# A change to a kernel

A Trainium2 kernel in raw Bass. Each change is traced through the code before it is run; then its result is given, and at the end why.

## The kernel

This version passes the check below. Parts that the changes do not touch are left out, as marked.

~~~python
from contextlib import ExitStack
from math import exp
import concourse.bass as bass
from concourse import mybir
import numpy as np
F32 = mybir.dt.float32
BF16 = mybir.dt.bfloat16
I32 = mybir.dt.int32
U8 = mybir.dt.uint8
ALU = mybir.AluOpType
ACT = mybir.ActivationFunctionType
AX_X = mybir.AxisListType.X
P = 128
B, S, D = 8, 512, 256
TB = S // P
NT = B * TB
KD = D // P
# ... lines 18 to 25 left out
STAGES = ["L0_xattn", "L0_ffn", "L1_xattn", "L1_ffn", "L2_xattn", "L2_ffn", "L3_xattn", "L3_ffn"]
# ... lines 27 to 37 left out
def shape_constants():
# ... lines 39 to 42 left out
    half = np.arange(2)
    for name, scale in (("of_head8", 64 ** -0.5), ("of_head4", 0.25)):
        out[name] = ((row[:, None] // HD) == half[None, :]).astype(f) * f(scale)
# ... lines 46 to 65 left out
    out["expert"] = np.broadcast_to(np.arange(8, dtype=f)[None, :], (P, 8)).copy()
    out["before"] = (q[:, None] < q[None, :]).astype(f)
    out["ones"] = np.ones((P, P), f)
    out["batch_slot"] = np.broadcast_to((q[:NT] // TB * 256).astype(f)[None, :], (P, NT)).copy()
    out["token"] = (np.arange(TB)[None, :] * P + p[:, None]).astype(f)
    out["region"] = np.broadcast_to((np.arange(NE) * (B * S + P)).astype(f)[None, :], (P, NE)).copy()
    out["slot_start"] = np.broadcast_to(P * np.arange(MOE_TILES, dtype=f)[None, :], (P, MOE_TILES)).copy()
    return out
ROTARY = ("cos_q", "sin_q", "cos_k", "sin_k")
OF_A_STAGE = ROTARY + ("earlier", "of_head8", "of_head4", "minus_max", "sums", "sums_of_tile")
# ... lines 76 to 113 left out
    def mark(self, ins):
        ins.then_inc(self.sem, 1)
        self.k += 1
# ... lines 117 to 126 left out
def flamingo_kernel(nc, T, out, stages):
    ctx = ExitStack()
    with ctx:
# ... lines 130 to 165 left out
        PS = ctx.enter_context(nc.psum_tensor("PS", [P, 8, 512], F32))
# ... lines 167 to 177 left out
        x_updated = sem("x_updated")
# ... lines 179 to 186 left out
        for k, name in enumerate(stages):
# ... lines 188 to 192 left out
            half = STAGES.index(name) % 2
            s.w = Carver(mem, half * W_N, (half + 1) * W_N)
            s.a = Carver(mem, 2 * W_N, 2 * W_N + A_N)
            s.mem = mem
            s.x_before = NT * k
# ... lines 198 to 215 left out
        def dve_layernorm(dve, order, s, i, last_read=None):
# ... lines 217 to 247 left out
        def stage_start(eng, s):
            if s.entered:
                return
            if not s.handed:
                eng.wait_ge(x_updated, s.x_before)
# ... lines 253 to 275 left out
        env.LN_MARKS, env.PS, env.act_copy_xnT, env.const = LN_MARKS, PS, act_copy_xnT, const
# ... lines 277 to 280 left out
        env.x_updated, env.xn, env.xnT, env.zeros_ready = x_updated, xn, xnT, zeros_ready
# ... lines 282 to 291 left out
        def _(sp):
            for k, s in enumerate(plans):
                if k > 0:
                    sp.wait_ge(x_updated, NT * k)
# ... lines 296 to 335 left out
        def _(act):
# ... lines 337 to 340 left out
            act.dma_start(tg[:, 0:4], T["g_xattn"].rearrange("(a n) -> a n", a=1).broadcast_to([P, 4])).then_inc(gates_loaded, 16)
            act.dma_start(tg[:, 4:8], T["g_ffn"].rearrange("(a n) -> a n", a=1).broadcast_to([P, 4])).then_inc(gates_loaded, 16)
# ... lines 343 to 377 left out
def plan_xattn(s, T, sem, small):
# ... lines 379 to 390 left out
    if s.rope:
        s.rotary = {n: take(w) for n, w in zip(ROTARY, (S, S, SC, SC))}
        s.first_loads += [(s.rotary[n], T["table_" + n]) for n in ("cos_k", "sin_k")]
    if s.masked:
        s.mask, s.mask_of_key = take(B * SC), take(B)
        mask = T["mask_L0" if s.rope else "mask_L1"].rearrange("a (b s) -> a b s", s=SC)
        s.mask_u8 = s.mask[:, 0:B * SC // 4].bitcast(U8)
        s.mask_of_key_u8 = s.mask_of_key[:, 0:B // 4].bitcast(U8)
        s.first_loads.append((s.mask_u8 if s.rope else s.mask, mask.rearrange("a b s -> a (b s)").broadcast_to([P, B * SC])))
        s.first_loads.append((s.mask_of_key_u8 if s.rope else s.mask_of_key, T["mask_of_key_L0" if s.rope else "mask_of_key_L1"]))
    s.loads += [weight(s.wq, "wq"), (s.bq, n["bq"])]
    if s.rope:
        s.loads += [(s.rotary[n], T["table_" + n]) for n in ("cos_q", "sin_q")]
    s.loads += [weight(s.wv, "wv"), (s.bv, T[f"{s.name}_bv"].broadcast_to([P, D])),
                (minus_max, T["table_minus_max"]),
                (s.sums, T["table_sums"]),
                (s.sums_of_tile.rearrange("p t n -> p (t n)"), T["table_sums_of_tile"]), weight(s.wo, "wo"), (s.bo, T[f"{s.name}_bo"].broadcast_to([P, D]))]
    s.kT = take(KD, B * SC)
    s.vbd = take(B, D)
    s.max = take(G, 2 * KD * TB)
    s.max_rest = take(G, 2 * KD * TB)
    s.max_parts = take(S // 2).bitcast(BF16)
    s.maxT = take(S).bitcast(BF16).rearrange("p (b n) -> p b n", b=2)
    take = s.a.take
    s.kbd = take(B, KD, P)
    s.qT = take(3, KD, S)
    s.gbo = take(D)
    s.mean_var, s.var_eps, s.rstd = take(NT, 2), take(NT), take(NT)
    s.probsT = take(KD, 4, S)
    s.o = take(2, KD, S)
    s.recip, s.recip_few = take(S), s.w.take(P)
    s.recip_end = s.a.at
    if L == "L1":
        s.a.at = s.previous.back_end
    if s.masked:
        s.keep = take(B * SC)
        s.bias_of_key = take(B)
        s.mask_row = take(B * SC // 2).bitcast(BF16)
        s.ones_row = take(P // 2).bitcast(BF16)
    if s.rope:
        s.raw, s.rot2 = take(KD, S), take(KD, S)
    s.handed = s.previous if L != "L0" else None
    s.stats_in_turn = {0: (2,), 1: (3, 4), 2: (5, 6, 7)} if L == "L3" else {0: (2, 3, 4), 1: (5, 6), 2: (7,)}
# ... lines 434 to 440 stand in the diff
    s.turns = B + 4 if s.front else B + 2
    s.units = plan_units(s, T, sem, small) if L == "L0" else None
    s.recips = T["recips"]
    s.sync_program = units_sync if s.units else recips_sync
    s.pe, s.act, s.dve, s.pool = xattn_pe, xattn_act, xattn_dve, xattn_pool
def turn_of(s, n):
    return n < B, 0 <= n - 1 < B, 0 <= n - 2 < B, s.front and 0 <= n - 3 < B, s.front and 0 <= n - 4 < B
def wait_for(eng, sem, value):
    if not (isinstance(value, int) and value <= 0):
        eng.wait_ge(sem, value)
def all_turns(eng, turn, order=None, marks=0):
    turn(0, 0, first=True)
    with eng.Fori(0, (B - 2) // 2) as j:
        if order is not None:
            order.turn(j, 2 * marks)
        turn(2 * j + 1, 1)
        turn(2 * j + 2, 0)
    if order is not None:
        order.end((B - 2) // 2)
    turn(B - 1, 1, ahead=False)
    turn(B, 0, ahead=False, drain=True)
BANK_O, BANK_DEN, BANK_M = 4, 5, 6
def routing_bank(b):
    return 0 if b >= B - 2 else BANK_M
def logits_bank(b):
    return 2 if b >= B - 2 else BANK_M
def max_part(s, part):
    n = 2 * KD * TB
    return s.max_parts.rearrange("p (g n) -> p g n", g=G)[:, :, part * n:(part + 1) * n]
def split_max(eng, order, s, b):
    eng.wait_ge(s.sems["max_ready"], 2 * (b + 1))
    order.mark(eng.tensor_copy(max_part(s, 0), s.max))
    order.settle()
    order.mark(eng.tensor_tensor(s.max_rest, s.max, max_part(s, 0), ALU.subtract))
    order.settle()
    order.mark(eng.tensor_copy(max_part(s, 1), s.max_rest))
    order.settle()
    eng.tensor_tensor(max_part(s, 2), s.max_rest, max_part(s, 1), ALU.subtract).then_inc(s.sems["max_split"], 1)
def spread_recips(sp, s, b, f):
# ... lines 480 to 485 left out
    sp.dma_start(s.recip, few.broadcast_to([NH // KD, HD, S])).then_inc(s.sems["recip_spread"], 16)
def fetch_partners(sp, s, b):
    sp.wait_ge(s.sems["q_ready"], KD * (b + 1))
    for even in range(2):
        sp.dma_start(s.rot2[even:P:2], s.raw[1 - even:P:2]).then_inc(s.sems["partners"], 16)
# ... lines 491 to 502 left out
def xattn_pe(pe, e, s):
    PS, nc = e.PS, e.nc
    pe.wait_ge(s.keys_loaded, 16 * len(s.first_loads))
    for f in range(KD):
# ... lines 507 to 509 left out
        last.then_inc(s.sems["k_psum"], 1)
# ... lines 511 to 513 left out
    if s.rope:
        pe.wait_ge(s.sems["k_ready"], KD)
        for f in range(KD):
            nc.tensor.matmul(PS[:, f, :], e.const("swap"), s.kT[:, f, :], start=True, stop=True)\
                .then_inc(s.sems["swap_psum"], 1)
    def token_values(p):
        wait_for(pe, s.sems["v_ready"], 2 * (p - 1))
# ... lines 521 to 524 left out
        last.then_inc(s.sems["v_psum"], 1)
# ... lines 526 to 531 left out
    def query(b, f):
# ... lines 533 to 536 left out
        last.then_inc(s.sems["q_psum"], 1)
    def first_partners(f):
        pe.wait_ge(s.sems["q_ready"], f + 1)
        nc.tensor.matmul(PS[:, BANK_M + f, :], e.const("swap"), s.raw[:, f, :], start=True, stop=True)\
            .then_inc(s.sems["swap_psum"], 1)
    def scores(b, f):
        if f == 0:
            pe.wait_ge(s.sems["q_roped"] if s.rope else s.sems["q_ready"], b + 1 if s.rope else KD * (b + 1))
# ... lines 545 to 547 left out
        qT = s.qT[:, b % 3, f, :]
        if s.masked:
            for g in range(G):
                row = s.mask_row[g * GR:g * GR + 1, :].rearrange("a (o b s) -> a o b s", o=1, s=SC)[:, :, s.of_turn[b]:s.of_turn[b] + 1, :]
                nc.tensor.matmul(PS[:, g, :], s.ones_row[g * GR:g * GR + 1, :],
                                 row.rearrange("a o b s -> a (o b) s").broadcast_to([1, HH, SC]), start=True, stop=False)
        for t in range(TB):
            for g in range(G):
                r = slice(g * GR, (g + 1) * GR)
                out = PS[:, g, :].rearrange("p (h t k) -> p h t k", h=2, t=TB)[:, :, t, :]
                last = nc.tensor.matmul(out, qT[r, t * P:(t + 1) * P], s.kbd[r, s.of_turn[b], f, :].rearrange("p (h k) -> p h k", h=2),
                                        start=not s.masked, stop=not s.masked or t == TB - 1)
        last.then_inc(s.sems["scores"], 1)
    def turn_max(b):
        pe.wait_ge(s.sems["max_split"], b + 1)
        if b == 0:
            pe.wait_ge(s.sems["v_ready"], B)
# ... lines 565 to 571 left out
    def scores_of_keys(b, f, after):
        pe.wait_ge(s.sems["maxT_ready"], b + 1)
        pe.wait_ge(s.sems["max_ready"], after)
        for g in range(G):
            r = slice(g * GR, (g + 1) * GR)
            nc.tensor.matmul(PS[:, g, :], s.kbd[r, s.of_turn[b], f, :], s.qT[r, b % 3, f, :], start=True, stop=False)
# ... lines 578 to 581 left out
    def values(b, f):
        if b == 0 and f == 0:
            pe.wait_ge(s.sems["v_ready"], B)
# ... lines 585 to 641 left out
        nc.tensor.matmul(out, e.const("before"), m.picked[:, TB * NE:(2 * TB + 1) * NE], start=True, stop=False)
# ... lines 643 to 651 left out
    pe.wait_ge(s.sems["keys"], 1)
    for n in range(B + 1 if s.front else s.turns):
        now, before, old, route, place = turn_of(s, n)
# ... lines 655 to 670 left out
        if n + 1 < B:
            if s.rope and n == 0:
                pe.wait_ge(s.sems["swap_read"], KD)
            else:
                pe.wait_ge(s.sems["q_ready"], KD * (n + 1))
            wait_for(pe, e.x_updated, s.x_before + TB * (n - 2) if n > 2 else 0)
# ... lines 677 to 691 left out
        def banks_free():
            if n + 1 < B:
                pe.wait_ge(s.sems["q_ready"], KD * (n + 2))
            else:
                wait_for(pe, e.x_updated, s.x_before + TB * min(n - 2, B) if n > 2 else 0)
# ... lines 697 to 719 left out
    if s.front:
        values(B - 1, 1)
        denominators(B - 1, 1)
        pe.wait_ge(e.x_updated, s.x_before + TB * (B - 1))
# ... lines 724 to 736 left out
def plan_units(s, T, sem, small):
    u = Names()
    u.token = s.w.take(D)
    s.loads.append((u.token, T["L0_ffn_q_routing_token"].broadcast_to([P, D])))
# ... lines 741 to 743 left out
    u.rnorm, u.scale, u.norm, u.shift, u.raw, u.dots = (c.take(NT) for _ in range(6))
# ... lines 745 to 747 left out
    u.sems = {n: sem(f"{s.name}_unit_{n}") for n in ("summed", "mean", "squared", "scaled", "ready", "product", "dot", "dots")}
# ... lines 749 to 764 left out
def sum_of_products(act, e, u, b):
    for t in range(TB):
        act.wait_ge(u.sems["product"], b + 1)
        tile = u.unit[:, b % 2, t, :]
        e.nc.scalar.activation(tile, tile, ACT.Copy, accum_out=u.raw[:, b * TB + t:b * TB + t + 1]).then_inc(u.sems["dot"], 1)
def product(pool, e, u, b):
    pool.wait_ge(u.stored[b % 2], 16 * (b // 2 + 1))
    tiles = u.unit[:, b % 2, :, :]
    e.nc.gpsimd.tensor_tensor(tiles, tiles, u.token.rearrange("p (o d) -> p o d", o=1).broadcast_to([P, TB, D]), ALU.mult)\
        .then_inc(u.sems["product"], 1)
def dots(pool, e, u, b):
    c = slice(b * TB, (b + 1) * TB)
    pool.wait_ge(u.sems["dot"], TB * (b + 1))
    e.nc.gpsimd.tensor_tensor(u.dots[:, c], u.raw[:, c], u.norm[:, c], ALU.mult).then_inc(u.sems["dots"], 1)
def xattn_act(act, order, e, s):
    PS, nc = e.PS, e.nc
# ... lines 781 to 784 left out
    for f in range(KD):
        act.wait_ge(s.sems["k_psum"], f + 1)
        nc.scalar.activation(s.kT[:, f, :], PS[:, s.k_bank + f, :], ACT.Identity, bias=s.bk[:, f:f + 1]).then_inc(s.sems["k_ready"], 1)
    def copy_xnT(b, k):
        act.wait_ge(s.xnT_psum, KD * b + k + 1)
        wait_for(act, s.sems["q_psum"], KD * b)
        nc.scalar.activation(e.xnT[:, k, :], PS[:, BANK_M + k, :], ACT.Copy).then_inc(s.xnT_ready, 1)
    def query(b, f):
        act.wait_ge(s.sems["q_psum"], KD * b + f + 1)
        if s.rope:
            wait_for(act, s.sems["q_roped"], b)
        nc.scalar.activation(s.raw[:, f, :] if s.rope else s.qT[:, b % 3, f, :], PS[:, BANK_M + f, :], ACT.Identity,
                             bias=s.bq[:, f:f + 1]).then_inc(s.sems["q_ready"], 1)
# ... lines 798 to 853 left out
    def unit_sums(b):
        act.wait_ge(e.x_updated, s.x_before + TB * (b + 1))
# ... lines 856 to 883 left out
    act.wait_ge(s.sems["keys"], 1)
    for n in range(B + 1 if s.front else s.turns):
        now, before, old, route, place = turn_of(s, n)
# ... lines 887 to 893 left out
        if handed and n == 1:
            act.wait_ge(e.x_updated, s.x_before)
# ... lines 896 to 900 left out
        if s.act_loads and 2 <= n < 6:
            act.wait_ge(e.x_updated, s.x_before)
# ... lines 903 to 942 left out
def xattn_dve(dve, order, e, s):
    PS = e.PS
    handed = s.handed if s.front else None
    def stats(b):
        if s.k == 0:
            dve.wait_ge(e.x_loaded[min(b, 2)], 16 * (B - 2) if b >= 2 else 16)
        if handed:
            dve.wait_ge(e.x_updated, s.x_before - NT + TB * (b + 1))
# ... lines 951 to 977 left out
    if s.masked:
        big = 3e38 if s.rope else 998244352.0
        order.mark(dve.tensor_scalar(s.mask_row, s.keep, 1.0, big, ALU.subtract, ALU.mult))
        order.mark(dve.tensor_scalar(s.bias_of_key, s.bias_of_key, 1.0, big, ALU.subtract, ALU.mult))
    if not s.front:
        apply(0)
    dve.wait_ge(s.sems["k_ready"], KD)
    if s.rope:
        cos = s.rotary["cos_k"].rearrange("p (o s) -> p o s", o=1).broadcast_to([P, B, SC])
        sin = s.rotary["sin_k"].rearrange("p (o s) -> p o s", o=1).broadcast_to([P, B, SC])
        for f in range(KD):
            dve.wait_ge(s.sems["swap_psum"], f + 1)
            order.mark(dve.tensor_tensor(s.probsT[:, 0, f, :].rearrange("p (b s) -> p b s", s=SC),
                                         PS[:, f, :].rearrange("p (b s) -> p b s", s=SC), sin, ALU.mult))
            kf = s.kT[:, f, :].rearrange("p (b s) -> p b s", s=SC)
            order.mark(dve.tensor_tensor(kf, kf, cos, ALU.mult))
        order.settle()
        order.mark(dve.tensor_tensor(s.kT, s.kT, s.probsT[:, 0, 0:KD, :], ALU.add))
    elif s.masked:
        for f in range(KD):
            order.mark(dve.tensor_tensor(s.kT[:, f, :], s.kT[:, f, :], s.keep, ALU.mult))
    order.settle()
    for f in range(KD):
        for h in range(2):
            order.mark(dve.tensor_scalar(s.kbd[:, :, f, h * SC:(h + 1) * SC], s.kT[:, f, :].rearrange("p (b s) -> p b s", s=SC),
                                         s.of_head[:, h:h + 1], None, ALU.mult))
    order.settle()
    dve.sem_inc(s.sems["keys"], 1)
    def place_values(p):
        dve.wait_ge(s.sems["v_psum"], p + 1)
        dve.wait_ge(s.sems["zeroed"], 2)
        src = PS[:, BANK_O + p % 2, :].rearrange("p (b j e d) -> p b j e d", b=2, e=2, d=HD)
        dst = s.vbd[:, 2 * p:2 * p + 2, :].rearrange("p b (j e d) -> p b j e d", e=2, d=HD)
        bv = s.bv.rearrange("p (o j e d) -> p o j e d", o=1, e=2, d=HD)
        for h in range(2):
            r = slice(h * SC, (h + 1) * SC)
            dve.tensor_tensor(dst[r, :, :, h, :], src[r, :, :, h, :], bv[r, :, :, h, :].broadcast_to([SC, 2, HH, HD]), ALU.add)\
                .then_inc(s.sems["v_ready"], 1)
# ... lines 1016 to 1024 stand in the diff
            dve.wait_ge(s.sems["swap_read"], KD)
        else:
# ... lines 1027 to 1032 stand in the diff
        dve.wait_ge(s.sems["scores"], 2 * b + f + 1)
        wait_for(dve, s.sems["maxT_psum"], b)
        dve.tensor_reduce(s.max[:, :, 8 * f:8 * f + 8],
                          PS[:, 0:G, :].rearrange("p g (a k) -> p g a k", k=SC), AX_X, ALU.max).then_inc(s.sems["max_ready"], 1)
    def reciprocals(b, f):
        dve.wait_ge(s.sems["den_psum"], KD * b + f + 1)
        if b == B - 1:
            dve.wait_ge(s.sems["o_ready"], KD * b + f)
            dve.reciprocal(s.recip, PS[:, BANK_DEN, :]).then_inc(s.sems["recip_ready"], 1)
        else:
            wait_for(dve, s.sems["recip_stored"], 16 * (KD * b + f))
            dve.reciprocal(s.recip_few, PS[:, BANK_DEN, 0:P]).then_inc(s.sems["recip_ready"], 1)
    def normalise(b, f):
        dve.wait_ge(s.sems["o_copied"], KD * b + f + 1)
        if b == B - 1:
            dve.wait_ge(s.sems["recip_ready"], KD * b + f + 1)
        else:
            dve.wait_ge(s.sems["recip_spread"], 16 * (KD * b + f + 1))
        o = s.o[:, b % 2, f, :]
        dve.tensor_tensor(o, o, s.recip, ALU.mult).then_inc(s.sems["o_ready"], 1)
    def add_out(b):
        dve.wait_ge(s.sems["biased"], b + 1)
        for t in range(TB):
            dve.wait_ge(s.sems["y_psum"], 2 * b + t // 2 + 1)
            tile = e.x_all[:, s.of_turn[b] * TB + t, :]
            dve.scalar_tensor_tensor(tile, PS[:, BANK_M + 1 - t // 2, (t % 2) * D:(t % 2 + 1) * D], s.gate, tile, ALU.mult, ALU.add)\
                .then_inc(e.x_updated, 1)
    m = s.front
    if m:
        order.mark(dve.memset(m.picked, 0.0))
        order.mark(dve.memset(m.pairs, 0.0))
        order.mark(dve.tensor_scalar(m.minus_gate, s.gate_out, -1.0, None, ALU.mult))
        order.mark(dve.memset(m.summed, 0.0))
        order.mark(dve.tensor_copy(m.next, e.const("region")))
        order.mark(dve.tensor_scalar(m.region_end, e.const("region"), float(RE), None, ALU.add))
    def place_rows(b):
        ranks = m.ranks[:, b % 2, :]
        dve.wait_ge(m.sems["ranks_ready"], b + 1)
        order.mark(dve.tensor_tensor(m.pos.rearrange("p (t n) -> p t n", n=NE), ranks[:, 0:TB * NE].rearrange("p (t n) -> p t n", n=NE),
                                     m.next.rearrange("p (o n) -> p o n", o=1).broadcast_to([P, TB, NE]), ALU.add))
        order.settle()
        order.mark(dve.tensor_tensor(m.placed, m.pick, m.pos.rearrange("p (o n) -> p o n", o=1).broadcast_to([P, 2, TB * NE]), ALU.mult))
# ... lines 1075 to 1091 left out
    def pick_experts(b):
# ... lines 1093 to 1104 left out
        order.mark(dve.tensor_tensor(
            m.pick.rearrange("p c (t n) -> p (c t) n", n=NE),
            e.const("expert").rearrange("p (o n) -> p o n", o=1).broadcast_to([P, 2 * TB, NE]),
            m.index_f[:, b % 2, :, :].rearrange("p c t -> p (c t)").rearrange("p (a o) -> p a o", o=1).broadcast_to([P, 2 * TB, NE]),
# ... lines 1109 to 1117 left out
    def norm_stats(b):
        dve.wait_ge(e.x_updated, s.x_before + TB * (b + 1))
# ... lines 1120 to 1148 left out
    dve.tensor_scalar(s.gbo, s.bo, s.gate, None, ALU.mult).then_inc(s.sems["setup"], 1)
    dve.wait_ge(s.sems["zeroed"], 2)
# ... lines 1151 to 1154 left out
    for n in range(B + 1 if s.front else s.turns):
        now, before, old, route, place = turn_of(s, n)
# ... lines 1157 to 1185 left out
        if now:
            if n == 0:
                dve.wait_ge(s.sems["zeroed"], 1)
# ... lines 1189 to 1199 left out
        if s.handed and not handed and n == 1:
            add_back(dve, e, s.handed, B - 1)
            dve.wait_ge(s.handed.sems["merged"], TB * B)
            dve.sem_inc(e.x_updated, NT)
# ... lines 1204 to 1233 left out
def xattn_pool(pool, order, e, s):
# ... lines 1235 to 1248 left out
    nc.gpsimd.memset(s.max_parts, 0.0).then_inc(s.sems["zeroed"], 1)
    nc.gpsimd.memset(s.vbd, 0.0).then_inc(s.sems["zeroed"], 1)
    if handed:
        xn_scales(0)
        for b in range(2, 5):
            tail_sum_on_pool(pool, e, handed, b)
    xn_scales(1)
    if handed:
        for b in range(5, B):
            tail_sum_on_pool(pool, e, handed, b)
    if s.handed and not handed:
        gather_back(pool, e, s.handed, B - 1)
    pool.wait_ge(s.sems["setup"], 1)
    def add_bias(b):
        pool.wait_ge(s.ln_ready, TB * (b + 1))
        tiles = e.x_all[:, s.of_turn[b] * TB:(s.of_turn[b] + 1) * TB, :]
        nc.gpsimd.tensor_tensor(tiles, tiles, s.gbo.rearrange("p (o d) -> p o d", o=1).broadcast_to([P, TB, D]),
                                ALU.add).then_inc(s.sems["biased"], 1)
    def step(ins):
        order.mark(ins)
        order.settle()
    def norm_powers(b):
        pool.wait_ge(m.sems["norm_var"], b + 1)
        wait_for(pool, m.sems["residual"], TB * (b - 1))
        nc.gpsimd.tensor_tensor(m.rstd[:, b % 2, :, :].rearrange("p c t -> p (c t)"), m.var.rearrange("p c t -> p (c t)"),
                                m.minus_half, ALU.pow).then_inc(m.sems["norm_rstd"], 1)
    def row_ends(b):
        y, par = m.y_rows[b % Y_BUFS], b % 2
        pool.wait_ge(m.sems["share_ready"], b + 1)
        pool.wait_ge(m.sems["y_ready"], TB * (b + 1))
        step(nc.gpsimd.tensor_scalar(m.weight, m.share[:, par, :], s.gate_out, None, ALU.mult))
        order.mark(nc.gpsimd.tensor_scalar(y[:, :, D].bitcast(I32), e.const("token"), float(b * S), None, ALU.add))
        order.mark(nc.gpsimd.tensor_copy(y[:, :, D + 1], m.index_f[:, par, 0, :]))
        step(nc.gpsimd.tensor_tensor(y[:, :, D + 2], m.ratio[:, par, :], m.weight, ALU.mult))
        step(nc.gpsimd.tensor_tensor(y[:, :, D + 3], m.weight, y[:, :, D + 2], ALU.subtract))
        pool.sem_inc(m.sems["meta_ready"], 1)
    def scatter(b, first, end):
        if b == 0 and first == 0:
            pool.wait_ge(m.filled, 16 * (NE + 1))
        pool.wait_ge(m.sems["slots"], b + 1)
        pool.wait_ge(m.sems["meta_ready"], b + 1)
        for i in range(first, end):
# ... lines 1291 to 1296 stand in the diff
        pool.wait_ge(u.sems["summed"], TB * (b + 1))
        nc.gpsimd.tensor_scalar(u.minus_mean[:, c], u.sum[:, c], -1.0 / D, None, ALU.mult).then_inc(u.sems["mean"], 1)
    def unit_scales(b):
        c = slice(b * TB, (b + 1) * TB)
        pool.wait_ge(u.sems["squared"], TB * (b + 1))
        step(nc.gpsimd.tensor_scalar(u.n2[:, c], u.ssq[:, c], 1.0 / D, LN_EPS, ALU.mult, ALU.add))
        step(nc.gpsimd.tensor_tensor(u.rstd[:, c], u.n2[:, c], e.minus_half[:], ALU.pow))
        step(nc.gpsimd.tensor_tensor(u.n2[:, c], u.rstd[:, c], u.rstd[:, c], ALU.mult))
        step(nc.gpsimd.tensor_tensor(u.n2[:, c], u.n2[:, c], u.ssq[:, c], ALU.mult))
        step(nc.gpsimd.tensor_scalar(u.n2[:, c], u.n2[:, c], 1e-24, None, ALU.max))
        step(nc.gpsimd.tensor_tensor(u.rnorm[:, c], u.n2[:, c], e.minus_half[:], ALU.pow))
        step(nc.gpsimd.tensor_tensor(u.scale[:, c], u.rstd[:, c], u.rnorm[:, c], ALU.mult))
        step(nc.gpsimd.tensor_tensor(u.norm[:, c], u.n2[:, c], u.rnorm[:, c], ALU.mult))
        nc.gpsimd.tensor_tensor(u.shift[:, c], u.minus_mean[:, c], u.scale[:, c], ALU.mult).then_inc(u.sems["scaled"], 1)
    def fold_gamma(w):
        c = s.next
        pool.wait_ge(c.weights_loaded, 16 * len(c.loads))
        for k in range(KD):
            g = c.gamma[w][:, k:k + 1]
            for matrix, times in ((c.wk, D ** 0.5), (c.wv, D ** 0.5), (c.wq, D ** 0.5 * CD ** -0.5)):
                nc.gpsimd.tensor_scalar(matrix[w][:, k, :], matrix[w][:, k, :], g, times, ALU.mult, ALU.mult)\
                    .then_inc(c.sems["setup"], 1)
    if u:
        add_bias(0)
        for n in range(B + 2):
            for b in s.stats_in_turn.get(n, ()):
# ... lines 1323 to 1328 stand in the diff
                fold_gamma(n)
            if n == B + 1:
                unit_scales(n - 3)
            if 0 <= n - 4:
                product(pool, e, u, n - 4)
            if n == B:
                dots(pool, e, u, n - 4)
            if 0 <= n - 3 < EARLY_UNITS and n != B + 1:
                unit_scales(n - 3)
            if 0 <= n - 4 < EARLY_UNITS - 2 and n != B:
                dots(pool, e, u, n - 4)
        return
    if not m:
        add_bias(0)
        for n in range(B):
            for b in s.stats_in_turn.get(n, ()):
                xn_scales(b)
            if n + 1 < B:
                add_bias(n + 1)
        return
    order.mark(nc.gpsimd.memset(m.minus_half, -0.5))
    order.settle()
    add_bias(0)
    for n in range(B + 1 if s.front else s.turns):
        now, before, old, route, place = turn_of(s, n)
        if place:
            row_ends(n - 4)
        for b in s.stats_in_turn.get(n, ()):
            xn_scales(b)
        if n + 1 < B:
            add_bias(n + 1)
        if route:
            norm_powers(n - 3)
        if place:
            if now:
                pool.wait_ge(s.sems["scores"], 2 * n + 2)
            scatter(n - 4, 0, 3)
            if before:
                pool.wait_ge(s.sems["shifted_psum"], 2 * n)
# ... lines 1368 to 1378 left out
def plan_ffn1(s, T, sem, small):
# ... lines 1380 to 1385 left out
    s.loads += [(s.q1, n["q1"].rearrange("p (k n) -> p k n", k=KD)),
                (s.sc1.rearrange("p k n -> p (k n)"), n["sc1"].broadcast_to([P, KD * FF])),
                (s.q2, n["q2"].rearrange("p (k n) -> p k n", k=KF)),
                (s.sc2.rearrange("p k n -> p (k n)"), n["sc2"].broadcast_to([P, KF * D])),
                (s.b1, n["b1"]), (s.gamma, n["gamma"]), (s.beta, n["beta"]), (s.b2, n["b2"].broadcast_to([P, D]))]
# ... lines 1391 to 1395 left out
    s.hn, s.gb2, s.half_gate = take(TB, D), take(D), take(1)
    s.sems = {n: sem(f"{s.name}_{n}") for n in (
        "setup", "var2_ready", "rstd2_ready", "hn_ready", "up_psum", "y_ready", "down_psum", "residual", "added")}
    s.handed = s.previous
    s.pe, s.act, s.dve, s.pool = ffn1_pe, ffn1_act, ffn1_dve, ffn1_pool
def ffn1_front_pe(pe, e, s, i):
    e.pe_transpose_xn(pe, s, i, src=s.hn, ready=s.sems["hn_ready"])
def ffn1_up(pe, e, s, i, n):
    if n == 0:
        pe.wait_ge(s.xnT_ready, KD * (i + 1))
    if n >= 2:
        pe.wait_ge(s.sems["y_ready"], KF * i + n - 1)
    for k in range(KD):
        last = e.nc.tensor.matmul(e.PS[:, 2 + n % 2, :], s.w1[:, k, n * P:(n + 1) * P], s.hT[:, k, :],
                                  start=k == 0, stop=k == KD - 1)
    last.then_inc(s.sems["up_psum"], 1)
def ffn1_pe(pe, e, s):
    PS, nc = e.PS, e.nc
    x = s.next
    def up(i, n):
        if i > 0:
            ffn1_up(pe, e, s, i, n)
    def down(i, t):
        wait_for(pe, s.sems["added"], TB * i + t - 1)
        for n in range(KF):
            if t == 0 and n >= KF - 2:
                pe.wait_ge(s.sems["y_ready"], KF * i + n + 1)
            last = nc.tensor.matmul(PS[:, 6 + t % 2, 0:D], s.yT[:, n, t * P:(t + 1) * P], s.w2[:, n, :],
                                    start=n == 0, stop=n == KF - 1)
        last.then_inc(s.sems["down_psum"], 1)
    for i in range(B):
        for n in range(4):
            up(i, n)
        if i > 0:
            xattn2_turn_rows(pe, e, x, i - 1)
        for n in range(4, 6):
            up(i, n)
        if i > 0:
# ... lines 1434 to 1456 stand in the diff
        if i + 1 < B:
            ffn1_front_pe(pe, e, s, i + 1)
        else:
            e.pe_transpose_xn(pe, x.next, 0)
        down(i, 3)
def ffn1_act(act, order, e, s):
    PS, nc = e.PS, e.nc
    x = s.next
    act.wait_ge(s.weights_loaded, 16 * len(s.loads))
    def front(i):
        for k in range(KD):
            act.wait_ge(s.xnT_psum, KD * i + k + 1)
            nc.scalar.activation(s.hT[:, k, :], PS[:, k, :], ACT.Identity, bias=s.beta[:, k:k + 1],
                                 scale=s.gamma[:, k:k + 1]).then_inc(s.xnT_ready, 1)
    def silu(i, n):
        act.wait_ge(s.sems["up_psum"], KF * i + n + 1)
        if n == 0:
            wait_for(act, s.sems["down_psum"], TB * i)
        nc.scalar.activation(s.yT[:, n, :], PS[:, 2 + n % 2, :], ACT.Silu, bias=s.b1[:, n:n + 1]).then_inc(s.sems["y_ready"], 1)
    front(0)
    for i in range(B):
        for n in range(4):
            silu(i, n)
        if i > 0:
            xattn2_copy_rows(act, e, x, i - 1)
        for n in range(4, KF):
            silu(i, n)
        if i == 0:
            xattn2_copy_keys(act, e, x)
        else:
            xattn2_exponentials(act, e, x, i - 1)
            xattn2_copy_probs(act, e, x, i - 1)
        if i + 1 < B:
            front(i + 1)
        else:
            e.act_copy_xnT(act, x.next, 0)
def ffn1_weights(dve, order, e, s, w):
    if w == 0:
# ... lines 1495 to 1497 left out
    else:
        order.mark(dve.scalar_tensor_tensor(s.w2, s.q2, 128.0, s.sc2, ALU.subtract, ALU.mult))
        order.settle()
        dve.tensor_scalar(s.gb2, s.b2, s.half_gate, None, ALU.mult).then_inc(s.sems["setup"], 1)
def ffn1_first_norm(dve, order, e, s, i):
    dve.wait_ge(e.x_updated, s.x_before - (NT - TB if i == 0 else 0))
# ... lines 1504 to 1522 left out
        order.mark(dve.bn_aggr(e.mean_var[:, t, :], e.stats[:, t, :]))
    order.settle()
    dve.tensor_scalar(e.var_eps[:], e.mean_var[:, :, 1], LN_EPS, None, ALU.add).then_inc(s.sems["var2_ready"], 1)
def ffn1_rows(dve, order, e, s, i):
    dve.wait_ge(s.sems["rstd2_ready"], i + 1)
    for t in range(TB):
        dve.tensor_scalar(s.hn[:, t, :], e.xn[:, t, :], e.mean_var[:, t, 0:1], e.rstd[:, t:t + 1],
                          ALU.subtract, ALU.mult).then_inc(s.sems["hn_ready"], 1)
def ffn1_dve(dve, order, e, s):
    PS = e.PS
    x = s.next
    def add_down(i, t):
        dve.wait_ge(s.sems["down_psum"], TB * i + t + 1)
        if t == 0:
            dve.wait_ge(s.sems["residual"], 2 * (i + 1))
        tile = e.x_all[:, OF_SLOT[i] * TB + t, :]
        dve.scalar_tensor_tensor(tile, PS[:, 6 + t % 2, 0:D], s.half_gate, tile, ALU.mult, ALU.add)\
            .then_inc(s.sems["added"], 1)
    for i in range(B):
        if i > 0:
            xattn2_norm(dve, order, e, x, i - 1)
        if i + 1 < B:
            ffn1_first_norm(dve, order, e, s, i + 1)
        else:
            ffn2_variance(dve, order, e, x.next, 0)
        if i > 0:
            xattn2_rows(dve, e, x, i - 1)
        if i + 1 < B:
            ffn1_second_norm(dve, order, e, s, i + 1)
            ffn1_rows(dve, order, e, s, i + 1)
        else:
            dve.wait_ge(s.sems["residual"], 2 * B)
            e.ln_apply(dve, x.next, 0)
        if i > 0:
            xattn2_shift(dve, order, e, x, i - 1)
            xattn2_sums(dve, order, e, x, i - 1)
        else:
            xattn2_masks(dve, order, e, x)
        add_down(i, 0)
# ... lines 1562 to 1572 stand in the diff
    x = s.next
    pool.wait_ge(s.sems["setup"], 1)
    def front(i):
        e.pool_rstd(pool, s, i)
        pool.wait_ge(s.sems["var2_ready"], i + 1)
        nc.gpsimd.tensor_tensor(e.rstd[:], e.var_eps[:], e.minus_half[:], ALU.pow).then_inc(s.sems["rstd2_ready"], 1)
    front(0)
    gate = s.gate.rearrange("p (o d) -> p o d", o=1).broadcast_to([P, TB, D])
    bias = s.gb2.rearrange("p (o d) -> p o d", o=1).broadcast_to([P, TB, D])
    for i in range(B):
        tiles = e.x_all[:, OF_SLOT[i] * TB:(OF_SLOT[i] + 1) * TB, :]
        pool.wait_ge(s.sems["hn_ready"], TB * (i + 1))
        nc.gpsimd.tensor_tensor(s.xng, e.xn[:], gate, ALU.mult).then_inc(s.sems["residual"], 1)
        pool.wait_ge(s.sems["residual"], 2 * i + 1)
        order.mark(nc.gpsimd.tensor_tensor(s.xng, s.xng, bias, ALU.add))
        order.settle()
        nc.gpsimd.tensor_tensor(tiles, tiles, s.xng, ALU.add).then_inc(s.sems["residual"], 1)
        if i > 0:
            xattn2_power(pool, e, x, i - 1)
        if i + 1 < B:
            front(i + 1)
        else:
            e.pool_rstd(pool, x.next, 0)
def plan_xattn2(s, T, sem, small):
    take = s.w.take
    s.wq, s.wk, s.wv = take(KD, D), take(KD, D), take(KD, D)
    s.bq, s.bk, s.bv = take(KD), take(KD), take(D)
    s.mask = take(TB, SC)
    n = {c: T[f"{s.name}_{c}"] for c in ("wq", "wk", "wv", "bq", "bk", "bv")}
    for c, w in (("wq", s.wq), ("wk", s.wk), ("wv", s.wv)):
        s.loads.append((w, n[c].rearrange("p (k n) -> p k n", k=KD)))
    s.loads += [(s.bq, n["bq"]), (s.bk, n["bk"]), (s.bv, n["bv"].broadcast_to([P, D])),
                (s.mask.bitcast(I32), T["mask_L2"].rearrange("(t p) s -> p t s", p=P))]
    s.a.at = s.a.at + KF * S
    take = s.a.take
    s.keep, s.bias = take(TB, SC), take(TB, SC)
    s.rows = take(TB, D)
    s.mean_var, s.var_eps, s.rstd = take(TB, 2), take(TB), take(TB)
    s.kT = s.rowsT = take(KD, B * SC)
# ... lines 1612 to 1619 left out
    s.sems = {n: sem(f"{s.name}_{n}") for n in (
        "k_psum", "k_ready", "qk_psum", "qk_ready", "v_psum", "v_ready", "scores", "shifted_ready",
# ... lines 1622 to 1624 left out
def xattn2_keys(pe, e, s):
    pe.wait_ge(e.sems_cleared, s.k - 1)
    pe.sem_inc(e.spare, 1)
    pe.wait_ge(s.weights_loaded, 16 * len(s.loads))
    for f in range(KD):
        for k in range(KD):
            last = e.nc.tensor.matmul(e.PS[:, 4 + f, :], s.wk[:, k, f * P:(f + 1) * P], e.ctx2T[:, k, :, 0:SC],
                                      start=k == 0, stop=k == KD - 1)
        last.then_inc(s.sems["k_psum"], 1)
def xattn2_queries_of_keys(pe, e, s, f):
    if f == 0:
        pe.wait_ge(s.sems["k_ready"], KD + 1)
    if f == 2:
        pe.wait_ge(s.sems["qk_ready"], 1)
    for k in range(KD):
        lhsT = s.wq[:, k, f * P:(f + 1) * P] if f < KD else s.bq_wide[:, k, :]
        last = e.nc.tensor.matmul(e.PS[:, 4 + f % 2, :], lhsT, s.kT[:, k, :], start=k == 0, stop=k == KD - 1)
    last.then_inc(s.sems["qk_psum"], 1)
def x2_value_bank(b):
    return (0, 0, 1, 1, 5, 5, 4, 4)[b]
def xattn2_values_of_keys(pe, e, s, half):
    for b in range(half * B // 2, (half + 1) * B // 2):
        if b >= B // 2:
            pe.wait_ge(s.sems["qk_ready"], 2 if x2_value_bank(b) == 5 else 3)
        for k in range(KD):
            last = e.nc.tensor.matmul(e.PS[0:SC, x2_value_bank(b), b % 2 * D:(b % 2 + 1) * D], e.ctx2T[:, k, b, 0:SC], s.wv[:, k, :],
                                      start=k == 0, stop=k == KD - 1)
        if b % 2 == 1:
            last.then_inc(s.sems["v_psum"], 1)
def xattn2_turn_rows(pe, e, s, j):
    e.pe_transpose_xn(pe, s, j, src=s.rows)
def xattn2_scores(pe, e, s, j):
# ... lines 1657 to 1659 left out
    if j == 0:
        pe.wait_ge(s.sems["v_ready"], B)
# ... lines 1662 to 1673 left out
def xattn2_out(pe, e, s, j, bank=0):
# ... lines 1675 to 1680 left out
def xattn2_copy_keys(act, e, s):
# ... lines 1682 to 1684 left out
    for f in range(KD):
        act.wait_ge(s.sems["k_psum"], f + 1)
        e.nc.scalar.activation(s.kT[:, f, :], e.PS[:, 4 + f, :], ACT.Identity, bias=s.bk[:, f:f + 1]).then_inc(s.sems["k_ready"], 1)
# ... lines 1688 to 1702 left out
def xattn2_masks(dve, order, e, s):
# ... lines 1704 to 1706 left out
    dve.tensor_copy(s.bq_wide, s.bq.rearrange("p (k o) -> p k o", o=1).broadcast_to([P, KD, P])).then_inc(s.sems["k_ready"], 1)
# ... lines 1708 to 1710 left out
def xattn2_add_bias(dve, e, s, half):
    for b in range(half * B // 2, (half + 1) * B // 2):
        dve.wait_ge(s.sems["v_psum"], b // 2 + 1)
        dve.tensor_tensor(s.v[0:SC, b, :], e.PS[0:SC, x2_value_bank(b), b % 2 * D:(b % 2 + 1) * D], s.bv[0:SC, :], ALU.add)\
            .then_inc(s.sems["v_ready"], 1)
# ... lines 1716 to 1736 left out
def xattn2_shift(dve, order, e, s, j):
    b = OF_SLOT[j]
    dve.wait_ge(s.sems["scores"], j + 1)
    qk_bias = s.qk_bias[:, b * SC:(b + 1) * SC].rearrange("p (o s) -> p o s", o=1).broadcast_to([P, TB, SC])
# ... lines 1741 to 1748 left out
    dve.tensor_tensor(s.sc, s.sc, s.maxes.rearrange("p (t o) -> p t o", o=1).broadcast_to([P, TB, SC]), ALU.subtract)\
# ... lines 1750 to 1758 left out
def xattn2_add(dve, e, s, j, bank=0):
    for t in range(TB):
        dve.wait_ge(s.sems["out_psum"], 2 * j + t // 2 + 1)
        tile = e.x_all[:, OF_SLOT[j] * TB + t, :]
        dve.scalar_tensor_tensor(tile, e.PS[:, bank + t // 2, t % 2 * D:(t % 2 + 1) * D], s.scale[:, t:t + 1], tile,
                                 ALU.mult, ALU.add).then_inc(e.x_updated, 2)
def xattn2_last_pe(pe, e, s):
# ... lines 1766 to 1780 left out
    xattn2_out(pe, e, s, j, bank=4)
    ffn2_own(pe, e, f, 3)
    pe.wait_ge(e.x_updated, f.x_before)
# ... lines 1784 to 1799 left out
def xattn2_last_dve(dve, order, e, s):
# ... lines 1801 to 1803 left out
    dve.tensor_copy(f.cT, f.c0.rearrange("p (k o) -> p k o", o=1).broadcast_to([P, KD, S])).then_inc(f.sems["c_ready"], 1)
# ... lines 1805 to 1811 left out
    xattn2_add(dve, e, s, j, bank=4)
# ... lines 1813 to 1819 left out
def plan_ffn2(s, T, sem, small):
# ... lines 1821 to 1832 left out
    s.loads += [(s.wo, T["L2_ffn_wo"].rearrange("p (k n) -> p k n", k=KD)),
                (s.uo, T["L2_ffn_uo"].rearrange("p (k n) -> p k n", k=KD)),
                (s.bo, T["L2_ffn_bo"].broadcast_to([P, D])), (s.c0, T["L2_ffn_in_c"])]
# ... lines 1836 to 1843 left out
    s.sems = {n: s.own_sem(f"{s.name}_{n}") for n in (
        "gate_psum", "gate_ready", "c_ready", "own_psum", "own_ready", "last_psum", "last_ready", "sum_ready", "pool_sum", "tanh_ready")}
# ... lines 1846 to 1867 left out
    PS, nc = e.PS, e.nc
# ... lines 1869 to 1926 left out
def tail_add(dve, e, f, b):
    dve.wait_ge(f.sems["tanh_ready"], b + 1)
    tiles = e.x_all[:, b * TB:(b + 1) * TB, :]
    dve.scalar_tensor_tensor(tiles, f.own[:, b * TB:(b + 1) * TB, :], f.gate, tiles, ALU.mult, ALU.add).then_inc(e.x_updated, TB)
# ... lines 1931 to 1988 left out
    m.sems = {n: sem(f"{s.name}_{n}") for n in (
        "norm_var", "norm_rstd", "norm_ready", "y_ready", "residual", "yT_psum", "yT_ready", "lr_psum", "lr_ready",
        "xn_shift", "diff_ready", "ratio_ready", "share_ready", "picked", "ranks_psum", "ranks_ready", "slots", "meta_ready")}
# ... lines 1992 to 2025 left out
    s.sems = {n: sem(f"{s.name}_{n}") for n in (
        "tiles_ready", "weights_ready", "rowT_psum", "rowT_ready", "up_psum", "gate_psum", "silu_ready", "meta_part", "meta_ready",
        "h_ready", "y_psum", "y_copied")}
# ... lines 2029 to 2072 left out
    PS, nc = e.PS, e.nc
# ... lines 2074 to 2120 left out
    PS, nc = e.PS, e.nc
# ... lines 2122 to 2171 left out
def moe_dve(dve, order, e, s):
    PS = e.PS
# ... lines 2174 to 2178 left out
    def wide(ap, axis, shape):
        return ap.rearrange("p (o a) -> p o a" if axis == 0 else "p (a o) -> p a o", o=1).broadcast_to(shape)
# ... lines 2181 to 2266 left out
def plan_colt(s, T, sem, small):
# ... lines 2268 to 2282 left out
    s.kT, s.qT, s.v = take(2, S), take(2, S), take(3, TB, P)
# ... lines 2284 to 2291 left out
    s.earlier = s.a.take(TB, S)
# ... lines 2293 to 2307 left out
    s.sems = {n: sem(f"{s.name}_{n}") for n in (
        "setup", "sumsq_ready", "rnorm_ready", "unit_ready", "dots_ready", "cd_psum",
# ... lines 2310 to 2315 left out
    for part in ("light", "heavy"):
        heavy = part == "heavy"
        names = ("loaded", "xT_psum", "xT_ready", "k_psum", "k_ready", "v_psum", "v_ready", "q_psum", "q_ready", "scores",
# ... lines 2319 to 2321 left out
        p.heavy, p.sems = heavy, {n: sem(f"{s.name}_{part}_{n}") for n in names}
# ... lines 2323 to 2345 left out
def colt_sync(sp, e, s):
# ... lines 2347 to 2370 left out
    sp.dma_start(s.row_scores, s.T["row_scores"].rearrange("(o n) -> o n", o=1).broadcast_to([P, B * S]))\
# ... lines 2372 to 2396 left out
    for i in range(B):
        if i >= 1 and i + 1 < B:
            sp.wait_ge(heavy.sems["v_psum"], CT * i)
# ... lines 2400 to 2430 left out
def colt_pe(pe, e, s):
    PS, nc = e.PS, e.nc
    pe.wait_ge(s.sems["setup"], 2 * 3 * KD)
# ... lines 2434 to 2436 left out
    def turn_x(i):
        pe.wait_ge(light.sems["loaded"], 16 * (i + 1))
        for k in range(KD):
            if i > 0:
                pe.wait_ge(light.sems["q_ready"] if k else light.sems["v_ready"], CT * i)
# ... lines 2442 to 2447 left out
    def keys(p, j):
        i, m = j // CT, j % CT
        if m == 0:
            if p.heavy and i == 0:
                pe.wait_ge(light.sems["v_ready"], LIGHT_STEPS)
            elif p.heavy:
                pe.wait_ge(p.sems["v_ready"], j)
# ... lines 2455 to 2459 left out
        else:
            pe.wait_ge(p.sems["v_ready"], j)
# ... lines 2462 to 2464 left out
        last.then_inc(p.sems["k_psum"], 1)
    def values_of_tokens(p, j):
        m = j % CT
        if p.heavy and j == 0:
            pe.wait_ge(light.sems["q_ready"], LIGHT_STEPS)
        elif m > 0 or p.heavy:
            pe.wait_ge(p.sems["q_ready"], j)
# ... lines 2472 to 2475 left out
        last.then_inc(p.sems["v_psum"], 1)
    def turn_routed(i):
        pe.wait_ge(heavy.sems["k_ready"], CT * i + 1)
# ... lines 2479 to 2484 left out
    def queries(p, j):
        i, m = j // CT, j % CT
        if p.heavy and m == 0:
            pe.wait_ge(p.sems["v_ready"], j + 1)
            pe.wait_ge(p.sems["qx_ready"], i + 1)
        else:
            pe.wait_ge(p.sems["k_ready"], j + 1)
# ... lines 2492 to 2495 left out
        last.then_inc(p.sems["q_psum"], 1)
    def light_scores(j):
        g = place(light, j)
        light_sems = light.sems
        pe.wait_ge(light_sems["k_ready"], j + 1)
        pe.wait_ge(light_sems["q_ready"], j + 1)
        wait_for(pe, light_sems["exp_ready"], 2 * j)
        for t in range(TB):
            for h in range(2):
                r, c = slice(h * CD, (h + 1) * CD), slice(t * P, (t + 1) * P)
                last = nc.tensor.matmul(PS[:, BANK_S + h, c], s.qT[r, g % 2, c], s.kT[r, g % 2, c], start=True, stop=True)
        last.then_inc(light_sems["scores"], 1)
    def heavy_scores(u):
        j, qt = u // QT, u % QT
        g = place(heavy, j)
        pe.wait_ge(heavy.sems["k_ready"], j + 1)
        pe.wait_ge(heavy.sems["q_ready"], j + 1)
# ... lines 2513 to 2515 left out
        for h in range(2):
            r = slice(h * CD, (h + 1) * CD)
            last = nc.tensor.matmul(PS[:, BANK_S + h, :], s.qT[r, g % 2, qt * P:(qt + 1) * P], s.kT[r, g % 2, :],
# ... lines 2519 to 2568 left out
    keys(light, 0)
    values_of_tokens(light, 0)
    queries(light, 0)
    for j in range(LIGHT_STEPS):
# ... lines 2573 to 2576 left out
        keys(p, nxt)
# ... lines 2578 to 2598 left out
    for u in range(HEAVY_STEPS + 3):
# ... lines 2600 to 2604 left out
        if u % QT == 0 and nxt < LIGHT_STEPS:
            keys(heavy, nxt)
# ... lines 2607 to 2623 left out
def colt_act(act, order, e, s):
    PS, nc = e.PS, e.nc
# ... lines 2626 to 2633 left out
    def copy_values(p, j):
        act.wait_ge(p.sems["v_psum"], j + 1)
        nc.scalar.activation(s.v[:, place(p, j) % 3, :, :], PS[:, BANK[p.heavy, "v", j], :].rearrange("p (t d) -> p t d", d=P),
                             ACT.Copy).then_inc(p.sems["v_ready"], 1)
    def copy_routed(i):
        act.wait_ge(heavy.sems["qx_psum"], i + 1)
        wait_for(act, heavy.sems["q_psum"], CT * i)
        nc.scalar.activation(s.hxT, PS[:, BANK[True, "r", i], :].rearrange("p (k n) -> p k n", k=KD), ACT.Copy)\
            .then_inc(heavy.sems["qx_ready"], 1)
    def copy_queries(p, j):
        wide = NQ if p.heavy else S
        act.wait_ge(p.sems["q_psum"], j + 1)
        nc.scalar.activation(s.qT[:, place(p, j) % 2, 0:wide], PS[:, BANK[p.heavy, "q", j], 0:wide], ACT.Copy)\
            .then_inc(p.sems["q_ready"], 1)
# ... lines 2648 to 2734 left out
def colt_dve(dve, order, e, s):
    PS = e.PS
# ... lines 2737 to 2743 left out
    def copy_keys(p, j):
        dve.wait_ge(p.sems["k_psum"], j + 1)
        dve.tensor_copy(s.kT[:, place(p, j) % 2, :], PS[:, BANK[p.heavy, "k", j], :]).then_inc(p.sems["k_ready"], 1)
# ... lines 2747 to 2769 left out
    for t in range(TB):
        n = b * TB + t
        order.mark(dve.tensor_tensor_reduce(s.junk4[:, t, :], u.unit[:, b % 2, t, :], u.token, 1.0, 0.0, ALU.mult, ALU.add,
                                            u.raw[:, n:n + 1]))
    order.settle()
    dve.tensor_tensor(u.dots[:, c], u.raw[:, c], u.norm[:, c], ALU.mult).then_inc(s.sems["dots_ready"], 1)
    def route_step(r):
        order.settle()
        order.mark(dve.scalar_tensor_tensor(s.e_min[0:B, :], s.e[0:B, :], s.limit[0:B, r % 2:r % 2 + 1], s.per_k[0:B, :].broadcast_to([B, S]),
# ... lines 2779 to 2917 left out
def colt_pool(pool, order, e, s):
# ... lines 2919 to 2937 left out
    for j in range(LIGHT_STEPS):
        pool.wait_ge(light.sems["recip_ready"], j + 1)
        for h in range(2):
            probs = s.probs[:, j % 2, h, :].rearrange("p (t k) -> p t k", k=P)
            recip = s.recip[:, j % 2, TB * h:TB * (h + 1)].rearrange("p (t o) -> p t o", o=1).broadcast_to([P, TB, P])
# ... lines 2943 to 3035 left out
~~~

## The check

Each version is built for the chip and then run in the instruction-level simulator with its race detector on. The run must end, and the outputs must be finite and agree with the reference within bounds. A version can fail by a data race, a semaphore race, a deadlock, NaN or inf, wrong values, a read of memory that it has not written, or a refusal by the build. The simulator fills memory that was never written with NaN and refuses most reads of bytes that still belong to an earlier tile. The race detector takes semaphore waits and drains, with what follows from them, as order. Queue order serves between TensorE's matmuls and transposes, except in the row-tile case below; on another engine it does not order a compute instruction's write after an earlier compute instruction's read, whatever the distance. It also counts as data races, when nothing orders them, two engines on one PSUM bank and 32-partition quadrant, reads included; two matmuls from different row tiles of one tiling mode into one bank and quadrant; and two Pool instructions in which different Q7 cores both read or both write the same 16 partitions, the cores being counted from each operand's start partition. A wait on an engine's compute instruction covers its earlier compute instructions. Most reads of SBUF or PSUM bytes last written under another tensor's name are refused, padding included.

## Change 1, to the kernel above

~~~diff
--- before.py
+++ after.py
@@ -434,7 +434,7 @@
     s.of_turn = tuple(reversed(range(B))) if L == "L1" else tuple(range(B))
     s.k_bank = 2 if L == "L1" else 0
     s.sems = {n: sem(f"{s.name}_{n}") for n in (
-        "k_psum", "k_ready", "v_psum", "v_ready", "keys", "zeroed", "setup", "q_psum", "q_ready", "swap_psum", "swap_read", "partners", "q_roped",
+        "k_psum", "k_ready", "v_psum", "v_ready", "keys", "zeroed", "setup", "q_psum", "q_ready", "swap_psum", "swap_read", "partners", "cos_ready", "q_roped",
         "scores", "max_ready", "max_split", "maxT_psum", "maxT_ready", "shifted_psum", "exp_ready", "pv_psum",
         "o_copied", "den_psum", "recip_ready", "recip_stored", "recip_spread", "o_ready", "y_psum", "biased")}
     s.front = plan_routing(s, T, sem, small) if L == "L3" else None
@@ -1016,9 +1016,9 @@
     def rotate(b):
         rot = s.qT[:, b % 3, :, :]
         dve.wait_ge(s.sems["q_ready"], KD * (b + 1))
-        order.mark(dve.tensor_tensor(rot, s.raw, s.rotary["cos_q"].rearrange("p (o s) -> p o s", o=1).broadcast_to([P, KD, S]),
-                                     ALU.mult))
         if b == 0:
+            order.mark(dve.tensor_tensor(rot, s.raw, s.rotary["cos_q"].rearrange("p (o s) -> p o s", o=1).broadcast_to([P, KD, S]),
+                                         ALU.mult))
             for f in range(KD):
                 dve.wait_ge(s.sems["swap_psum"], KD + f + 1)
                 dve.tensor_tensor(s.rot2[:, f, :], PS[:, BANK_M + f, :], s.rotary["sin_q"], ALU.mult).then_inc(s.sems["swap_read"], 1)
@@ -1027,6 +1027,7 @@
             dve.wait_ge(s.sems["partners"], 32 * b)
             order.mark(dve.tensor_tensor(s.rot2, s.rot2, s.rotary["sin_q"].rearrange("p (o s) -> p o s", o=1).broadcast_to([P, KD, S]),
                                          ALU.mult))
+            dve.wait_ge(s.sems["cos_ready"], b)
         order.settle()
         dve.tensor_tensor(rot, rot, s.rot2, ALU.add).then_inc(s.sems["q_roped"], 1)
     def maxima(b, f):
@@ -1291,6 +1292,10 @@
             t, c = i // 2, i % 2
             nc.gpsimd.indirect_dma_start(m.T["slots"], bass.IndirectOffsetOnAxis(m.slot_u[:, b % 2, c * TB + t:c * TB + t + 1], 0),
                                          m.y_rows[b % Y_BUFS][:, t, :], None).then_inc(m.scattered_s[b % Y_BUFS], 16)
+    def cos_part(b):
+        pool.wait_ge(s.sems["q_ready"], KD * (b + 1))
+        nc.gpsimd.tensor_tensor(s.qT[:, b % 3, :, :], s.raw, s.rotary["cos_q"].rearrange("p (o s) -> p o s", o=1).broadcast_to([P, KD, S]),
+                                ALU.mult).then_inc(s.sems["cos_ready"], 1)
     u = s.units
     def unit_mean(b):
         c = slice(b * TB, (b + 1) * TB)
@@ -1323,6 +1328,7 @@
                 xn_scales(b)
             if n + 1 < B:
                 add_bias(n + 1)
+                cos_part(n + 1)
             if 0 <= n - 3 < EARLY_UNITS:
                 unit_mean(n - 3)
             if n < 2:
@@ -1434,23 +1440,19 @@
             xattn2_scores(pe, e, x, i - 1)
         for n in range(6, KF):
             up(i, n)
-        if i == 0:
-            xattn2_keys(pe, e, x)
         down(i, 0)
-        if i == 0:
-            xattn2_queries_of_keys(pe, e, x, 0)
-            xattn2_queries_of_keys(pe, e, x, 1)
-        else:
+        if i > 0:
             xattn2_turn_probs(pe, e, x, i - 1)
         down(i, 1)
-        if i == 0:
-            xattn2_queries_of_keys(pe, e, x, 2)
-            xattn2_values_of_keys(pe, e, x, 0)
-        else:
+        if i > 0:
             xattn2_out(pe, e, x, i - 1)
         down(i, 2)
         if i == 0:
-            xattn2_values_of_keys(pe, e, x, 1)
+            xattn2_keys(pe, e, x)
+            for f in range(3):
+                xattn2_queries_of_keys(pe, e, x, f)
+            for half in range(2):
+                xattn2_values_of_keys(pe, e, x, half)
             pe.wait_ge(x.sems["v_ready"], B // 2)
         else:
             pe.wait_ge(e.x_updated, s.x_before + 2 * TB * i)
@@ -1562,11 +1564,10 @@
         add_down(i, 1)
         if i > 0:
             xattn2_add(dve, e, x, i - 1)
-        else:
-            xattn2_add_bias(dve, e, x, 0)
         add_down(i, 2)
         if i == 0:
-            xattn2_add_bias(dve, e, x, 1)
+            for half in range(2):
+                xattn2_add_bias(dve, e, x, half)
         add_down(i, 3)
 def ffn1_pool(pool, order, e, s):
     nc = e.nc
~~~

### Trace

1. Hunks in order.
- 434: adds semaphore `cos_ready` to each plan made by `plan_xattn`.
- 1016/1027: in `rotate(b)`, the cosine multiply into `s.qT[:, b % 3]` stays on the Vector engine only for b = 0. For b > 0 there is a wait `cos_ready >= b` before the final add.
- 1291: new Pool function `cos_part(b)`, which reads `s.raw` and `cos_q`, writes `s.qT[:, b % 3]` and increments `cos_ready`.
- 1323: `cos_part(n + 1)` after `add_bias(n + 1)` in the `if u:` loop.
- 1434: in `ffn1_pe` at i = 0, keys, queries-of-keys and values move from before and between the `down` calls to after `down(0, 2)`; banks 4, 5, 0, 1.
- 1562: in `ffn1_dve` at i = 0, both `xattn2_add_bias` halves now follow `add_down(0, 2)`.

2. Who reaches `rotate` and `cos_part`? `s.units` is set only for L0, and the mask names (`"mask_L0" if s.rope else "mask_L1"`) tie rope to L0. The Pool branch `if u:` therefore serves the same stage as `rotate`. L1 and L3 gain a semaphore that they never use.

3. Counts. The Pool loop runs n = 0..9, and `cos_part(n + 1)` sits inside `if n + 1 < B`, so b = 1..7: seven increments. `rotate(1)` waits for 1, `rotate(4)` for 4, `rotate(7)` for 7. Value b means that `cos_part(1..b)` completed. Only Pool increments this semaphore, so the count is exact.

4. Is `s.raw` overwritten while Pool reads it? The Activation engine's `query(b + 1, f)` runs `wait_for(act, s.sems["q_roped"], b + 1)`. That value comes from the add of `rotate(b)`, which runs after `dve.wait_ge(s.sems["cos_ready"], b)`. Pool's read for b is finished by then. In the other direction, `pool.wait_ge(s.sems["q_ready"], KD * (b + 1))` gives 4 for b = 1 and 16 for b = 7, both halves written. The chain closes both ways.

5. Is `cos_q` loaded before Pool's first read? Pool has no printed wait on the load. For b = 1, q_ready 4 needs `query(1, f)`, which needs q_roped 1, which needs `rotate(0)`. That instruction reads `cos_q` on the Vector engine, so the load was ordered before it and the order passes on to Pool.

6. Does Pool write `qT` slot b % 3 while TensorE still reads token b − 3? For b = 3 the slot is 0, and its readers are `scores(0)` and `scores_of_keys(0, f)`. Pool's q_ready wait covers Activation's `query(3)`, which waits for TensorE's `q_psum` of query 3. For n >= 1 query n + 1 is guarded inside turn n by `q_ready KD * (n + 1)`, so query 3 belongs to turn 2, and a wait on it covers TensorE's earlier instructions. The calls of `scores_of_keys` lie in omitted lines; `before` at turn 1 means n − 1 = 0, which points to turn 1. The first writer used to be the Vector engine under this same q_ready wait, so the write is no earlier in TensorE's order. The earlier write of the slot by `rotate(0)` is covered through q_roped.

7. Pool then Vector on the same slot: the multiply lands, `cos_ready` rises, and the add reads and writes `rot`. `order.settle()` still covers the marked sine product on `rot2`. For b = 0 the cosine product keeps its mark. One mark fewer for b > 0 matters only under `all_turns` with a fixed mark count; the printed Vector loop is a plain Python `for`.

8. Operand legality: both inputs and the output are F32 SBUF views over 128 partitions from 0, with a broadcast input as `product` has. There is no PSUM operand, which the Trainium skill's GPSIMD page would forbid. Each Q7 core keeps to its own 16 partitions, so no two cores meet over these bytes. `cos_part` reads nothing that the neighbouring Pool instruction wrote.

9. Can Pool now block something that feeds `cos_part`? Pool runs `add_bias(0)` before the loop, and its iteration 0 is `xn_scales(2,3,4)`, `add_bias(1)`, `cos_part(1)`, `fold_gamma(0)`. `rotate(1)` would lock with Pool if the Vector engine issued `stats(2..4)` only after it. Likewise, at iteration n, `unit_mean(n - 3)` and `product(n - 4)` now follow `cos_part(n + 1)`; if Activation in turn n waited for those before `query(n + 1)`, both would wait for ever. The turn bodies of these two engines are left out (lines 798-942, 1157-1199). What is printed: `unit_sums(b)` waits for `x_updated TB * (b + 1)`, delivered by `add_out(b)`, which belongs to a token two turns old, while `query(n + 1)` needs rotate(n) and the normalised rows. Nothing printed closes a cycle, but the order inside a turn stays unseen.

10. Now `ffn1_pe` at i = 0. The order is down 0, 1, 2, then keys, f = 0, 1, 2, halves 0 and 1, wait v_ready 4, front(1), down 3. `down(0, 2)` waits for `added >= 1`, which `add_down(0, 0)` gives. `add_down(0, 2)` waits for down_psum 3, which TensorE reaches before the keys.

11. Does the Vector engine arrive in time? It runs masks, add_down 0, 1, 2, both bias halves, add_down 3. `xattn2_masks` precedes add_down 0, so TensorE's `down(0, 2)` now depends on the masks finishing before any key exists. If an omitted line in masks waited for key or query results this would lock; its printed line reads only `s.bq`, and it supplies the third `k_ready`. `queries_of_keys(0)` waits for KD + 1 = 3: two from Activation, one from masks. Activation reaches `xattn2_copy_keys` after its eight-or-so silus, which need nothing from the keys.

12. Banks. Keys use 4 and 5; f = 0 and 1 overwrite them after `k_ready` 3; f = 2 takes bank 4 after qk_ready 1. Values 0..3 go to banks 0, 0, 1, 1, whose earlier reader, `front(0)`, precedes the silus in Activation's queue; `down` waited for their y_ready. Values 4, 5 use bank 5 after qk_ready 2, and 6, 7 bank 4 after qk_ready 3. `down` uses 6 and 7, so no bank is shared with `add_down`.

13. Freeing. v_psum reaches 4, one per pair. `add_bias(0)` waits 1, 1, 2, 2 and `add_bias(1)` waits 3, 3, 4, 4. TensorE's `v_ready >= 4` means that banks 0 and 1 have been read, then `ffn1_front_pe(1)` may write there. Banks 5 and 4 may still be under read; the next use of either comes after the wait for `v_ready` B in `xattn2_scores(…, 0)` at j == 0. `down(0, 3)` waits for added 2, already given. `add_down(0, 3)` follows and no cycle forms.

14. Semaphore number: three more names in all. The chip has 256 per core, and the total cannot be formed from the printed lines, as semaphores are cleared and apparently shared between stages.

15. Weighing. Data order for the new Pool access closes everywhere it can be checked; the moved TensorE block keeps its waits and bank releases. The residual risks are a Pool cycle through the omitted turn bodies, then the semaphore total. The riskiest access is Pool's read of `s.raw` against Activation's next query, closed by `dve.wait_ge(s.sems["cos_ready"], b)` ahead of the `q_roped` increment. The forecast is a pass, with deadlock the likeliest alternative.

Verdict before the run: it passes the check (chance of passing: 77 in 100).

### Result

The version failed with a data race.

~~~text
PsumBankConflict: PSUM bank conflict (core 0): DVE READ(PS) and the earlier PE WRITE(PS) both use PSUM bank 6, partitions 0-31, and nothing orders them: the earlier instruction is PE instruction #4933 and engine DVE is only synchronized with PE instructions through #4932.
Prior Instruction I-20456 :  PE Matmult out=[dt.float32@PS_set+3072:[[4096, 128], [1, 256]]] in=[dt.float32@mem_set+11264:[[35532, 128], [1, 256]], dt.float32@mem_set+18432:[[35532, 128], [1, 128]]] start_tensor_calc=True stop_tensor_calc=False tile_size=(128, 128) tile_position=(0, 0) 
Current Instruction I-9209 : DVE TensorScalarPtr wait:S[L1_xattn_y_psum]>=16 out=[dt.float32@x_all_set+512:[[9216, 128], [1, 256]]] in=[dt.float32@PS_set+3072:[[4096, 128], [1, 256]], dt.float32@tg_set+1:[[8, 128], [1, 1]], dt.float32@x_all_set+512:[[9216, 128], [1, 256]]] op0=AluOpType.mult reverse0=False op1=AluOpType.add reverse1=False apply_transpose=False is_tensor_scalar_addr=False is_scalar_tensor_tensor=True is_tensor_tensor_scan=False negate_second_output=False  update:S[x_updated]++1
~~~

## Trying a fix

The current instruction is `add_out(7)` of `L1_xattn`, t = 2: `y_psum` >= 2 * 7 + 1 + 1 = 16, bank BANK_M + 1 - 1 = 6, and x tile 2 because L1 reverses its tokens. The prior one is the opening matmul of `down(0, 0)`, n = 0, into bank 6, columns 0 to 255. `down(0, 0)` waits only for `y_ready`, and only at its last two n. Before the change `xattn2_keys` stood ahead of it; its `sems_cleared` wait likely carried the end of L1. The move to after `down(i, 2)` took that order away; step 12 compared the banks with `add_down` only. TensorE needs L1's last addition before bank 6 or 7 is written. `x_updated` >= `s.x_before` states exactly that, and one wait ahead of `down(0, 0)` also covers `down(0, 1)` in bank 7.

~~~diff
--- before.py
+++ after.py
@@ -1441,4 +1441,6 @@
         for n in range(6, KF):
             up(i, n)
+        if i == 0:
+            pe.wait_ge(e.x_updated, s.x_before)
         down(i, 0)
         if i > 0:
~~~

The count `s.x_before` needs every L1 `add_out`, so both banks are read before `down(0, 0)`. The Vector engine reaches it without any `down`: `ffn1_first_norm(1)` waits for the same count. The next increments, from `xattn2_add`, follow TensorE's own later work, so no semaphore race arises. The keys keep their waits. The main risk is a second fault in the moved block, such as a left-out line of `xattn2_masks` that waits for query results. Chance of passing: 84 in 100.

The patched version passed the check.

The pass confirms that the missing order before `down(0, 0)` was the fault, and no second fault showed; the patched version was not run on a chip. The patch cures it without excess: bank 6 is read until t = 3, the last addition counted. The Pool part and the moved block stay. "step 12 compared the banks with `add_down` only" holds for banks 6 and 7; for 0 and 1 it named `front(0)`. The word on `sems_cleared` rests on left-out lines.

## Why change 1 failed

The rule that decides is that two engines on one PSUM bank and quadrant need an order between them; the check states it, and so does the Trainium skill's PSUM page. Before the change, the waits at the head of `xattn2_keys` must have given this order, as the diff takes nothing else from TensorE's queue ahead of `down(0, 0)`. That page reports a hardware error and wrong reads, and the matmul also overwrites the unread result, so a chip is exposed to harm.

The trace in hindsight. Step 10 missed the fault by an omission. It listed the new order "down 0, 1, 2, then keys" and checked `added` for `down(0, 2)`, but did not ask what `down(0, 0)` waits for, nor which waits left the front with `xattn2_keys`: `sems_cleared` and `weights_loaded`. Step 15's claim that the block "keeps its waits" missed that matmuls outside the block had depended on them.

The last sentence of step 12 is also false as written: "`down` uses 6 and 7, so no bank is shared with `add_down`". `add_down` reads `PS[:, 6 + t % 2, 0:D]`, the very banks; down_psum and added order that pair. For these two banks the step ignored the previous stage's reader, the printed `add_out`.

The Pool cycle and the semaphore total feared in steps 9 and 14 did not stop the patched version, which keeps the Pool change and passes.

To carry over. When a block is moved later on an engine's queue, list the waits in it and check each instruction that now comes before them; for a matmul, check it against the last readers of the same PSUM bank and quadrant, those of the previous stage too.
